# A change to a kernel

A Trainium2 kernel in raw Bass. Each change is traced through the code before it is run; then its result is given, and at the end why.

## The inputs

From the reference program:

~~~python
kernel_name = 'mk_adaln_attn_ffn_d1_seqx_r8_0e911f'
~~~

The reference program's inputs, by name, type and shape:

~~~text
x: float32 [32, 32, 128]
itok_B_0_15: int32 [32]
itok_B_0_2: int32 [32]
L0_cond_weights: float32 [16, 128, 128]
L0_cond_b: float32 [16, 128]
L0_attn_time_decay: float32 [128]
L0_attn_time_first: float32 [128]
L0_attn_time_mix_key: float32 [1, 1, 128]
L0_attn_time_mix_value: float32 [1, 1, 128]
L0_attn_time_mix_receptance: float32 [1, 1, 128]
L0_attn_w_key: float32 [128, 128]
L0_attn_w_value: float32 [128, 128]
L0_attn_w_receptance: float32 [128, 128]
L0_attn_w_output: float32 [128, 128]
L0_attn_rms_key: float32 [128]
L0_attn_rms_value: float32 [128]
L0_attn_rms_receptance: float32 [128]
L0_attn_rms_output: float32 [128]
L0_cond2_W1: float32 [128, 32]
L0_cond2_b1: float32 [32]
L0_cond2_v: float32 [32]
L0_ffn_shared_gate: float32 [128, 352]
L0_ffn_shared_up: float32 [128, 352]
L0_ffn_shared_down: float32 [352, 128]
L0_ffn_routed_gate: float32 [7, 128, 352]
L0_ffn_routed_up: float32 [7, 128, 352]
L0_ffn_routed_down: float32 [7, 352, 128]
L0_ffn_Wr: float32 [128, 7]
L0_ffn_routing_bias: float32 [7]
~~~

## The kernel

This version passes the check below. Parts that the changes do not touch are left out, as marked.

~~~python
from contextlib import ExitStack
import concourse.bass as bass
from concourse import mybir
ALU = mybir.AluOpType
ACT = mybir.ActivationFunctionType
AX_X = mybir.AxisListType.X
F32 = mybir.dt.float32
F32R = mybir.dt.float32r
BF16 = mybir.dt.bfloat16
I32 = mybir.dt.int32
P = 128
B, T, D = 32, 32, 128
SUBJECTS = 16
GATHER = {"vector": (0, 7), "scalar": (7, 13), "gpsimd": (13, 16)}
TILES = B * T // P
HALVES = 2
HB = B // HALVES
HT = TILES // HALVES
N = HB * T
TP = T + 1
HID = 352
CH = [(0, 128), (128, 128), (256, HID - 256)]
NCH = len(CH)
E_ROUTED = 7
E_ALL = E_ROUTED + 1
A_DIM = 32
GU = 2 * HID
PACK = GU + NCH * D
ROUND = 12582912.0
RMS_EPS = 1e-8
TINY = 1e-5
WIDE = 128
BIG = 1e30
COL = {n: i for i, n in enumerate(
    ["decay", "first", "mix_k", "mix_v", "mix_r", "rms_k", "rms_v", "rms_r", "rms_o"])}
def adaln_attention_ffn(nc, x, x_t, subject, prompt_type, cond, cols, attn_w, w1, b1_v,
                        router_w, router_b, experts, out):
    ctx = ExitStack()
    with ctx:
        def sb(name, shape, dt=F32):
            return ctx.enter_context(nc.sbuf_tensor(name, shape, dt))
        def sem(name):
            return ctx.enter_context(nc.semaphore(name))
        x_tok = sb("x_tok", [P, TILES, D])
        x_ch = sb("x_ch", [P, B, T])
        subj = sb("subj", [1, B], I32)
        ptype_i = sb("ptype_i", [P, TILES], I32)
        cond_w = sb("cond_w", [P, B, D + 1])
        vec = sb("vec", [P, len(COL)])
        aw = sb("aw", [P, 4, D])
        w1_sb = sb("w1_sb", [P, A_DIM])
        b1v = sb("b1v", [A_DIM, 2])
# ... lines 53 to 57 left out
        ident = sb("ident", [P, P])
        ones = sb("ones", [P, P])
        zeros = sb("zeros", [P, N], BF16)
        zero_col = sb("zero_col", [P, 1])
# ... lines 62 to 76 left out
        scan_w = sb("scan_w", [P, HB, TP])
        abs_sum = sb("abs_sum", [P, 4])
        w_mean = sb("w_mean", [P, 4])
        w_scale = sb("w_scale", [P, 4])
        w_back = sb("w_back", [P, 4])
        w_round = sb("w_round", [P, 4, D])
        w_clip = sb("w_clip", [P, 4, D])
        w_q = sb("w_q", [P, 4, D], BF16)
        h_pad = sb("h_pad", [P, HALVES, HB, TP])
        shifted = sb("shifted", [P, HALVES, 3, N])
# ... lines 87 to 114 left out
        blocks = sb("blocks", [P, HALVES, HT, P])
        y = x_ch[:].rearrange("p (h b) t -> p h (b t)", h=HALVES)
        y_hi = sb("y_hi", [P, HALVES, N], F32R)
        y_lo = sb("y_lo", [P, HALVES, N], F32R)
# ... lines 119 to 126 left out
        yw_lo = [sb(f"yw_lo{i}", [P, N], F32R) for i in range(2)]
        silu, hid = mixed[:, 0, 0:2, :], mixed[:, 1, 0:2, :]
        hid_hi = [sb(f"hid_hi{i}", [P, N], F32R) for i in range(NCH)]
        hid_lo = [sb(f"hid_lo{i}", [P, N], F32R) for i in range(NCH)]
        acc_sb = square[:, :, 0, :]
        final = weighted[:].rearrange("p h m n -> p (h m n)")[:, 0:TILES * D].rearrange(
            "p (n d) -> p n d", n=TILES)
        ps = [ctx.enter_context(nc.psum_tensor(f"ps{i}", [P, 512], F32)) for i in range(8)]
        gate_ps, up_ps, bc_ps, acc_ps = ps[0:2], ps[2:4], ps[4:6], ps[6:8]
        def tiles(ap):
            return ap.rearrange("p (n c) -> p n c", n=HT)
        def steps(ap):
            return ap.rearrange("p (b t) -> p b t", t=T)
        def lane(ap, n):
            return ap.broadcast_to([P, n])
        names = """in_subj in_xt in_vec in_aw in_small in_x in_type in_cond stored
            const_ready zeros_ready zero_ready ident_ready one_less_done decay_done log_w_ready scan_ready abs_ready
            tot_ready w_q_ready back_ready penalty_ready count_ready ptype_ready
            h_ps h_ready shift_ready mix_ready square_ready weighted_ready weighted_r weighted_t sumsq_ready
            meansq_ready rms_ready scale_ready scale_bc quant_ready proj_ready back_bc back_sb
            k_ready eps_ready val_ready newv_ready e2v_ready r_ready exp_r_ready dec_arg_ready new_arg_ready dec_ready new_ready
            old_arg_ready new_u_arg_ready e1_ready e2_ready tau_ready alpha_ready old_v_ready numerator_ready o_ready sq_o wo_ready wo_t sumsq_o meansq_o rms_o scale_o
            bc_o quant_o out_ps x2_ready x2_t_ps x2_t_ready w1_ps tanh_ready score_ps
            soft_arg exp_s blocks_ready pooled_ps y_ready y_hi_ready y_split logit_ps
            exp_l route_ready vec_step pool_step pool_in
            weight_split column_ready expert_used bc_ready yw_ready yw_hi_ready yw_split gu_ready silu_ready
            hid_ready hid_hi_ready hid_split acc_ready acc_out out_t out_ready""".split()
        s = {n: sem(n) for n in names}
        gathered = {k: sem("gathered_" + k) for k in GATHER}
        table = "a subject's number is a row of the table of subjects"
        def gather(name, engine, eng, copy, between=lambda: None):
            first, end = GATHER[name]
            eng.wait_ge(s["in_subj"], 16)
            who = [nc.values_load_multi_w_load_instructions(
                subj[0:1, half * HB + first:half * HB + end], engines=[engine], min_val=0,
                max_val=SUBJECTS - 1, skip_runtime_bounds_check_because=table)[1]
                for half in range(HALVES)]
            eng.wait_ge(s["in_cond"], 16)
            for half in range(HALVES):
                if half:
                    between()
                for k in range(end - first):
                    b = half * HB + first + k
                    copy(cond_w[:, b:b + 1, :], cond_all[:, bass.ds(who[half][k], 1), :]
                         ).then_inc(gathered[name], 1)
        expert_in = [sem(f"expert_in{b}") for b in range(2)]
        block = ctx.enter_context(nc.Block())
        @block.sync
        def _(sp):
            sp.dma_start(subj[:], subject).then_inc(s["in_subj"], 16)
            sp.dma_start(cond_all[:].rearrange("p s d -> p (s d)"), cond).then_inc(s["in_cond"], 16)
            sp.dma_start(aw[:].rearrange("p m d -> p (m d)"), attn_w).then_inc(s["in_aw"], 16)
            sp.dma_start(x_ch[:].rearrange("p b t -> p (b t)"), x_t).then_inc(s["in_xt"], 16)
            for g in range(4):
                sp.dma_start(ptype_i[32 * g:32 * g + 32, :],
                             prompt_type[g:g + 1, :].broadcast_to([32, TILES])
                             ).then_inc(s["in_type"], 16)
            sp.dma_start(x_tok[:], x.rearrange("b t d -> (b t) d").rearrange("(n p) d -> p n d", p=P)
                         ).then_inc(s["in_x"], 16)
            sp.dma_start(w1_sb[:], w1).then_inc(s["in_small"], 16)
            sp.dma_start(b1v[:], b1_v).then_inc(s["in_small"], 16)
            sp.dma_start(wr[:, 0:E_ROUTED], router_w).then_inc(s["in_small"], 16)
            sp.dma_start(rbias[:], router_b.broadcast_to([P, E_ROUTED])).then_inc(s["in_small"], 16)
            for k, (first, end) in GATHER.items():
                sp.wait_ge(gathered[k], HALVES * (end - first))
            for e in range(2):
                sp.dma_start(raw[:, e, :], experts[e]).then_inc(expert_in[e], 16)
            with sp.Fori(0, E_ALL // 2 - 1) as i:
                for b in range(2):
                    sp.wait_ge(s["weight_split"], i * 2 + (b + 1))
                    sp.dma_start(raw[:, b, :], experts[bass.ds(i * 2 + (b + 2), 1)].rearrange(
                        "e p n -> p (e n)")).then_inc(expert_in[b], 16)
            sp.wait_ge(s["out_ready"], 1)
            o_v = out.rearrange("b t d -> (b t) d").rearrange("(n p) d -> p n d", p=P)
            sp.dma_start(o_v[:, 0:HT, :], final[:, 0:HT, :]).then_inc(s["stored"], 16)
            sp.wait_ge(s["out_ready"], 2)
            sp.dma_start(o_v[:, HT:, :], final[:, HT:, :]).then_inc(s["stored"], 16)
            sp.wait_ge(s["stored"], 32)
        @block.gpsimd
        def _(pool):
            step = [0]
            def then(ins):
                step[0] += 1
                ins.then_inc(s["pool_step"], 1)
                pool.wait_ge(s["pool_step"], step[0])
# ... lines 212 to 214 left out
            pool.affine_select(out=ident[:], in_=ident[:], compare_op=ALU.not_equal, fill=1.0, base=0,
                               pattern=[[-1, P]], channel_multiplier=1).then_inc(s["ident_ready"], 1)
            pool.memset(ones[:], 1.0).then_inc(s["const_ready"], 1)
            pool.memset(zero_col[:], 0.0).then_inc(s["const_ready"], 1)
            pool.memset(wr[:, E_ROUTED:], 0.0).then_inc(s["const_ready"], 1)
            pool.memset(neg_half[:], -0.5).then_inc(s["const_ready"], 1)
            pool.memset(h_pad[:, :, :, 0:1], 0.0).then_inc(s["const_ready"], 1)
            pool.memset(k_pad[:, :, :, 0:1], 0.0).then_inc(s["const_ready"], 1)
            pool.memset(dec_pad[:, :, :, 0:1], 0.0).then_inc(s["const_ready"], 1)
            pool.memset(new_pad[:, :, :, 0:1], 0.0).then_inc(s["const_ready"], 1)
            pool.memset(newv_pad[:, :, :, 0:1], 0.0).then_inc(s["const_ready"], 1)
            pool.memset(blocks[:], 0.0).then_inc(s["const_ready"], 1)
            pool.wait_ge(s["const_ready"], 10)
            for g in range(4):
                then(pool.iota(diff[32 * g:32 * g + 32, :], pattern=[[1, T]], base=0,
                               channel_multiplier=-1, allow_small_or_imprecise_dtypes=True))
            then(pool.iota(rank[:], pattern=[[-1, E_ROUTED]], base=E_ROUTED, channel_multiplier=0,
                           allow_small_or_imprecise_dtypes=True))
            then(pool.tensor_scalar(below[:], diff[:], 0.0, None, ALU.is_le))
            then(pool.tensor_scalar(above[:], diff[:], 0.0, None, ALU.is_ge))
            then(pool.tensor_tensor(other[:], below[:], above[:], ALU.add))
            then(pool.tensor_scalar(other[:], other[:], -1.0, 2.0, ALU.mult, ALU.add))
            gather("gpsimd", mybir.EngineType.Pool, pool, pool.tensor_copy)
            pool.wait_ge(s["in_type"], 64)
            then(pool.tensor_copy(ptype[:], ptype_i[:]))
            then(pool.tensor_scalar(is_kind[:, 0, :], ptype[:], 0.0, None, ALU.is_equal))
            then(pool.tensor_scalar(is_kind[:, 1, :], ptype[:], 1.0, None, ALU.is_equal))
            then(pool.tensor_tensor(is_kind[:, 2, :], is_kind[:, 0, :], is_kind[:, 1, :], ALU.add))
            then(pool.tensor_scalar(is_kind[:, 2, :], is_kind[:, 2, :], -1.0, 1.0, ALU.mult, ALU.add))
            shape = [P, TILES, T]
            def term(dst, kind, rows):
                then(pool.tensor_tensor(dst[:], is_kind[:, kind, :].unsqueeze(2).broadcast_to(shape),
                                        rows[:].unsqueeze(1).broadcast_to(shape), ALU.mult))
# ... lines 248 to 252 left out
            pool.tensor_scalar(penalty[:], mask[:], BIG, -BIG, ALU.mult, ALU.add
                               ).then_inc(s["penalty_ready"], 1)
            for half in range(HALVES):
                pool.wait_ge(s["mix_ready"], 3 * half + 3)
# ... lines 257 to 259 left out
            for half in range(HALVES):
                pool.wait_ge(s["meansq_ready"], half + 1)
                pool.tensor_tensor(stat[:, half, 1, :], stat[:, half, 0, :], neg_half[:], ALU.pow
                                   ).then_inc(s["rms_ready"], 1)
            def minus(dst, a, b, done):
                pool.tensor_tensor(dst, a, b, ALU.subtract).then_inc(s[done], 1)
            def wkv_args(half):
                old, new = eps[:, half, :, 0:T], eps[:, half, :, 1:TP]
                pool.wait_ge(s["eps_ready"], half + 1)
                minus(steps(dec_arg[:, half, :]), old, new, "dec_arg_ready")
                minus(steps(new_arg[:, half, :]), k_pad[:, half, :, 1:TP], new, "new_arg_ready")
                pool.wait_ge(s["tau_ready"], half + 1)
                minus(steps(arg[:, half, 0, :]), old, steps(tau[:, half, :]), "old_arg_ready")
            def values(half):
                pool.wait_ge(s["new_ready"], half + 1)
                pool.wait_ge(s["val_ready"], half + 1)
                pool.tensor_tensor(newv_pad[:, half, :, 1:TP], new_pad[:, half, :, 1:TP],
                                   steps(val[:, half, :]), ALU.mult).then_inc(s["newv_ready"], 1)
                pool.wait_ge(s["e2_ready"], half + 1)
                pool.tensor_tensor(prod[:, half, 2, :], e12[:, half, 1, :], val[:, half, :], ALU.mult
                                   ).then_inc(s["e2v_ready"], 1)
            def numerator(half):
                pool.wait_ge(s["e1_ready"], half + 1)
                pool.wait_ge(s["alpha_ready"], half + 1)
                pool.tensor_tensor(steps(prod[:, half, 1, :]), steps(e12[:, half, 0, :]),
                                   alpha[:, half, :, 0:T], ALU.mult).then_inc(s["old_v_ready"], 1)
                pool.wait_ge(s["old_v_ready"], half + 1)
                pool.wait_ge(s["e2v_ready"], half + 1)
                pool.tensor_tensor(prod[:, half, 1, :], prod[:, half, 1, :], prod[:, half, 2, :],
                                   ALU.add).then_inc(s["numerator_ready"], 1)
# ... lines 290 to 299 left out
            def split(e, pair, b):
                w = raw[:, b, :]
                pool.wait_ge(expert_in[b], (pair + 1) * 16)
                pool.tensor_tensor(w_hi[b][:], w, zero_col[:].broadcast_to([P, PACK]), ALU.add).then_inc(s["pool_in"], 1)
                pool.wait_ge(s["pool_in"], e + 1)
                pool.tensor_tensor(w_lo[b][:], w, w_hi[b][:].bitcast(F32), ALU.subtract
                                   ).then_inc(s["weight_split"], 1)
# ... lines 307 to 313 left out
        def _(act):
            act.dma_start(vec[:], cols).then_inc(s["in_vec"], 16)
            act.wait_ge(s["in_vec"], 16)
            act.activation(decay[:], vec[:, 0:1], ACT.Exp).then_inc(s["decay_done"], 1)
            gather("scalar", mybir.EngineType.Activation, act,
                   lambda o, x: act.activation(o, x, ACT.Copy))
            def per_half(f):
                for half in range(HALVES):
                    f(half)
            def shift(half):
                act.wait_ge(s["h_ready"], half + 1)
                act.wait_ge(s["one_less_done"], 1)
                for m in range(3):
                    act.activation(steps(shifted[:, half, m, :]), h_pad[:, half, :, 0:T], ACT.Identity,
                                   scale=one_less[:, m:m + 1]).then_inc(s["shift_ready"], 1)
            def squares(half):
                for m in range(3):
                    act.wait_ge(s["mix_ready"], 3 * half + m + 1)
                    act.activation(square[:, half, m, :], mixed[:, half, m, :], ACT.Square
                                   ).then_inc(s["square_ready"], 1)
# ... lines 334 to 336 left out
            def backs(half):
                for m in range(3):
                    act.wait_ge(s["back_bc"], 3 * half + m + 1)
                    act.activation(back[:, half, m, :], ps[4 * half][:], ACT.Copy
                                   ).then_inc(s["back_sb"], 1)
            per_half(backs)
            def exps(half):
                act.wait_ge(s["dec_arg_ready"], half + 1)
# ... lines 345 to 356 left out
                act.activation(exp_r[:, half, :], rec[:, half, :], ACT.Exp, scale=-1.0
                               ).then_inc(s["exp_r_ready"], 1)
            per_half(exps)
            def weigh_o(half):
                act.wait_ge(s["o_ready"], half + 1)
                act.activation(square[:, half, 0, :], mixed_o[:, half, :], ACT.Square
                               ).then_inc(s["sq_o"], 1)
                act.activation(weighted[:, half, 0, :], mixed_o[:, half, :], ACT.Identity,
                               scale=vec[:, 8:9]).then_inc(s["wo_ready"], 1)
            per_half(weigh_o)
            def x2_copy(half):
                act.wait_ge(s["x2_t_ps"], half + 1)
                act.activation(x2_t[:, half, :], ps[4 * half + 1][:], ACT.Copy
                               ).then_inc(s["x2_t_ready"], 1)
            def score_tanh(half):
                act.wait_ge(s["w1_ps"], half + 1)
                act.wait_ge(s["in_small"], 64)
                act.activation(tanh_t[:, half, :], ps[4 * half + 2][0:A_DIM, :], ACT.Tanh,
                               bias=b1v[:, 0:1]).then_inc(s["tanh_ready"], 1)
            def softmax(half):
                act.wait_ge(s["soft_arg"], half + 1)
                act.activation(soft[:, half], scores[:, half], ACT.Exp).then_inc(s["exp_s"], 1)
# ... lines 379 to 384 left out
            def y_copy(half):
                act.wait_ge(s["pooled_ps"], half + 1)
                act.activation(y[:, half, :], ps[4 * half + 1][:], ACT.Copy).then_inc(s["y_ready"], 1)
                act.activation(y_hi[:, half, :], ps[4 * half + 1][:], ACT.Copy
                               ).then_inc(s["y_hi_ready"], 1)
            per_half(y_copy)
            act.activation(yw_hi[1][:], ps[5][:], ACT.Copy).then_inc(s["y_hi_ready"], 1)
            act.wait_ge(s["yw_ready"], 2)
            act.activation(gate_e[:, 1], gate_e[:, 0], ACT.Exp, scale=-1.0).then_inc(s["exp_l"], 1)
            def yw_high(n, b):
                act.wait_ge(s["yw_ready"], n + 1)
                act.activation(yw_hi[b][:], yw, ACT.Copy).then_inc(s["yw_hi_ready"], 1)
            def chunk(q, b, c):
                rows = CH[c][1]
                act.wait_ge(s["gu_ready"], q + 1)
                act.activation(silu[0:rows, b, :], gate_ps[b][0:rows, :], ACT.Silu
                               ).then_inc(s["silu_ready"], 1)
            def high(q, b, c):
                rows = CH[c][1]
                act.wait_ge(s["hid_ready"], q + 1)
                act.activation(hid_hi[c][0:rows, :], hid[0:rows, b, :], ACT.Copy
                               ).then_inc(s["hid_hi_ready"], 1)
# ... lines 407 to 410 left out
            def body(i, last):
                for u in range(4):
                    for c in range(NCH):
                        k = NCH * u + c
                        if not (last and u == 3):
                            chunk(i * (4 * NCH) + (k + 3), (k + 3) % 2, c)
                        if last and u == 3 and c == 0:
                            act.wait_ge(s["acc_ready"], 1)
                        if not (last and u == 3 and c > 0):
                            high(i * (4 * NCH) + (k + 2), k % 2, (c + 2) % NCH)
                        if c == 0 and not (last and u >= 2):
                            yw_high(i * 4 + (u + 2), u % 2)
            with act.Fori(0, E_ALL // 2 - 1) as i:
                body(i, False)
            body(E_ALL // 2 - 1, True)
            for half in range(HALVES):
                act.wait_ge(*((s["acc_ready"], 1) if half == 0 else (s["expert_used"], E_ALL)))
                act.activation(acc_sb[:, half, :], acc_ps[half][:], ACT.Copy).then_inc(s["acc_out"], 1)
        @block.vector
        def _(v):
            step = [0]
            def then(ins):
                step[0] += 1
                ins.then_inc(s["vec_step"], 1)
                v.wait_ge(s["vec_step"], step[0])
            def weight_sums():
                v.wait_ge(s["in_aw"], 16)
                v.tensor_reduce(abs_sum[:], aw[:], AX_X, ALU.add, apply_absolute_value=True
                                ).then_inc(s["abs_ready"], 1)
            def note(ins):
                step[0] += 1
                ins.then_inc(s["vec_step"], 1)
                return step[0]
            gather("vector", mybir.EngineType.DVE, v, v.tensor_copy, weight_sums)
            v.wait_ge(s["in_vec"], 16)
            v.tensor_scalar(one_less[:], vec[:, 2:5], -1.0, 1.0, ALU.mult, ALU.add
                            ).then_inc(s["one_less_done"], 1)
            v.wait_ge(s["decay_done"], 1)
            v.tensor_scalar(log_w[:], decay[:], -1.0, None, ALU.mult).then_inc(s["log_w_ready"], 1)
            v.wait_ge(s["log_w_ready"], 1)
            v.wait_ge(s["const_ready"], 10)
            then(v.tensor_scalar(scan_w[:, :, 1:TP], h_pad[:, 0, :, 0:1].broadcast_to([P, HB, T]),
                                 log_w[:, 0:1], None, ALU.add))
            v.memset(scan_w[:, :, 0:1], -BIG).then_inc(s["scan_ready"], 1)
            v.wait_ge(s["tot_ready"], 1)
            then(v.tensor_scalar(w_mean[:], ps[7][:, 0:4], 1.0 / (D * D), TINY, ALU.mult, ALU.max))
            then(v.reciprocal(w_scale[:], w_mean[:]))
            v.tensor_scalar(w_back[:], w_mean[:], 1.0 / 127.0, None, ALU.mult).then_inc(s["back_ready"], 1)
            for m in range(4):
                last = v.tensor_scalar(w_round[:, m, :], aw[:, m, :], w_scale[:, m:m + 1], ROUND,
                                       ALU.mult, ALU.add)
            then(last)
            then(v.tensor_scalar(w_clip[:], w_round[:], -ROUND, 1.0, ALU.add, ALU.min))
            v.tensor_scalar(w_q[:], w_clip[:], -1.0, None, ALU.max).then_inc(s["w_q_ready"], 1)
            def per_half(f):
                for half in range(HALVES):
                    f(half)
            def h_out(half):
                v.wait_ge(s["h_ps"], half + 1)
                v.tensor_tensor(h_pad[:, half, :, 1:TP], steps(ps[4 * half][:]),
                                cond_w[:, half * HB:(half + 1) * HB, D:D + 1].broadcast_to([P, HB, T]),
                                ALU.add).then_inc(s["h_ready"], 1)
            def mix(half):
                v.wait_ge(s["h_ready"], half + 1)
                for m in range(3):
                    v.wait_ge(s["shift_ready"], 3 * half + m + 1)
                    v.scalar_tensor_tensor(out=steps(mixed[:, half, m, :]), in0=h_pad[:, half, :, 1:TP],
                                           scalar=vec[:, 2 + m:3 + m], in1=steps(shifted[:, half, m, :]),
                                           op0=ALU.mult, op1=ALU.add).then_inc(s["mix_ready"], 1)
            def weigh(half):
                for m in range(2):
                    v.wait_ge(s["mix_ready"], 3 * half + m + 1)
                    v.tensor_scalar(weighted[:, half, m, :], mixed[:, half, m, :], vec[:, 5 + m:6 + m],
                                    None, ALU.mult).then_inc(s["weighted_ready"], 1)
            h_out(0)
            mix(0)
            h_out(1)
            weigh(0)
            mix(1)
            weigh(1)
            def mean_squares(half, n, sumsq, meansq_sem):
                v.wait_ge(sumsq[0], half + 1)
                v.tensor_scalar(stat[:, half, 0, 0:n], sumsq[1], 1.0 / D, RMS_EPS, ALU.mult, ALU.add
                                ).then_inc(meansq_sem, 1)
            def peaks(half, n, turned):
                for m in range(n // HT):
                    v.wait_ge(turned, n // HT * half + m + 1)
                    last = v.tensor_reduce(stat[:, half, 2, HT * m:HT * m + HT],
                                           tiles(ps[4 * half + 1 + m][:]), AX_X, ALU.max,
                                           apply_absolute_value=True)
                then(last)
            def scale_rows(half, n, rms_sem, back_w, done):
                st = stat[:, half]
                v.wait_ge(rms_sem, half + 1)
                then(v.tensor_tensor(st[:, 3, 0:n], st[:, 2, 0:n], st[:, 1, 0:n], ALU.mult))
                then(v.tensor_scalar(st[:, 4, 0:n], st[:, 3, 0:n], TINY, None, ALU.max))
                then(v.reciprocal(st[:, 5, 0:n], st[:, 4, 0:n]))
                v.scalar_tensor_tensor(out=st[:, 6, 0:n], in0=st[:, 1, 0:n], scalar=127.0,
                                       in1=st[:, 5, 0:n], op0=ALU.mult, op1=ALU.mult).then_inc(done, 1)
                v.tensor_tensor(st[:, 7, 0:n].rearrange("p (m n) -> p m n", n=HT),
                                st[:, 4, 0:n].rearrange("p (m n) -> p m n", n=HT), back_w,
                                ALU.mult).then_inc(done, 1)
            v.wait_ge(s["back_ready"], 1)
            for half in range(HALVES):
                mean_squares(half, 3 * HT, (s["sumsq_ready"], ps[4 * half][:, 0:3 * HT]),
                             s["meansq_ready"])
                peaks(half, 3 * HT, s["weighted_t"])
            for half in range(HALVES):
                scale_rows(half, 3 * HT, s["rms_ready"],
                           w_back[:, 0:3].unsqueeze(2).broadcast_to([P, 3, HT]), s["scale_ready"])
            def quantise(half):
                got = [0] * 3
                for m in range(4):
                    if m < 3:
                        v.wait_ge(s["scale_bc"], 3 * half + m + 1)
                        v.wait_ge(*((s["weighted_ready"], 2 * half + m + 1) if m < 2 else
                                    (s["weighted_r"], half + 1)))
                        got[m] = note(v.tensor_tensor(scaled[:, half, m, :], weighted[:, half, m, :],
                                                      ps[4 * half + 1 + m][:], ALU.mult))
                    if m:
                        v.wait_ge(s["vec_step"], got[m - 1])
                        v.tensor_scalar(quant[:, half, m - 1, :], scaled[:, half, m - 1, :], ROUND, -ROUND,
                                        ALU.add, ALU.add).then_inc(s["quant_ready"], 1)
            per_half(quantise)
            def wkv_args(half):
                v.wait_ge(s["proj_ready"], 3 * half + 1)
# ... lines 537 to 542 left out
                v.tensor_tensor_scan(eps[:, half].rearrange(flat), scan_w[:].rearrange(flat),
                                     k_pad[:, half].rearrange(flat), 0.0, ALU.add, ALU.max
                                     ).then_inc(s["eps_ready"], 1)
                v.wait_ge(s["eps_ready"], half + 1)
                old, k = eps[:, half, :, 0:T], k_pad[:, half, :, 1:TP]
                v.scalar_tensor_tensor(out=steps(tau[:, half, :]), in0=k, scalar=vec[:, 1:2], in1=old,
                                       op0=ALU.add, op1=ALU.max).then_inc(s["tau_ready"], 1)
                v.wait_ge(s["tau_ready"], half + 1)
                v.scalar_tensor_tensor(out=steps(arg[:, half, 1, :]), in0=k, scalar=vec[:, 1:2],
# ... lines 552 to 557 left out
                v.tensor_tensor(val[:, half, :], ps[4 * half + 2][:], back[:, half, 1, :], ALU.mult
                                ).then_inc(s["val_ready"], 1)
            per_half(wkv_args)
            def wkv_sums(half):
                flat = "p b t -> p (b t)"
# ... lines 563 to 583 left out
            def wkv_quotient(half, divisor):
                pr = prod[:, half]
                v.wait_ge(s["vec_step"], divisor)
                then(v.reciprocal(pr[:, 0, :], pr[:, 3, :]))
                v.wait_ge(s["numerator_ready"], half + 1)
                v.tensor_tensor(mixed_o[:, half, :], pr[:, 1, :], pr[:, 0, :], ALU.mult
                                ).then_inc(s["o_ready"], 1)
            def mean_squares_o(half):
                mean_squares(half, HT, (s["sumsq_o"], ps[4 * half][:, 0:HT]), s["meansq_o"])
            def scale_rows_o(half):
                scale_rows(half, HT, s["rms_o"], w_back[:, 3:4].unsqueeze(2).broadcast_to([P, 1, HT]),
                           s["scale_o"])
            def quantise_o(half):
                v.wait_ge(s["bc_o"], half + 1)
                then(v.tensor_tensor(scaled[:, half, 0, :], weighted[:, half, 0, :],
                                     ps[4 * half + 2][:], ALU.mult))
                v.tensor_scalar(quant[:, half, 0, :], scaled[:, half, 0, :], ROUND, -ROUND,
                                ALU.add, ALU.add).then_inc(s["quant_o"], 1)
            def residual(half):
                v.wait_ge(s["out_ps"], half + 1)
                v.wait_ge(s["in_x"], 16)
                for n in range(HT):
                    t = half * HT + n
                    last = v.scalar_tensor_tensor(out=x2[:, t, :], in0=ps[4 * half + 3][:, n * D:(n + 1) * D],
                                                  scalar=stat[:, half, 7, n:n + 1], in1=x_tok[:, t, :],
                                                  op0=ALU.mult, op1=ALU.add)
                last.then_inc(s["x2_ready"], 1)
# ... lines 611 to 621 left out
            quantise_o(1)
            v.wait_ge(s["penalty_ready"], 1)
            v.tensor_reduce(count[:], mask[:], AX_X, ALU.add).then_inc(s["count_ready"], 1)
            def soft_in(half):
                v.wait_ge(s["score_ps"], half + 1)
                for g in range(4):
                    r = slice(32 * g, 32 * g + 32)
                    last = v.tensor_tensor(scores[r, half], tiles(ps[4 * half][:])[r, :, 32 * g:32 * g + 32],
                                           penalty[r, half * HT:(half + 1) * HT, :], ALU.add)
                then(last)
                then(v.tensor_reduce(row[:, half, 0, :], scores[:, half], AX_X, ALU.max))
                v.tensor_tensor(scores[:, half], scores[:, half],
                                row[:, half, 0, :].unsqueeze(2).broadcast_to([P, HT, T]), ALU.subtract
                                ).then_inc(s["soft_arg"], 1)
            def soft_out(half):
                v.wait_ge(s["exp_s"], half + 1)
                v.wait_ge(s["count_ready"], 1)
                then(v.tensor_reduce(row[:, half, 1, :], soft[:, half], AX_X, ALU.add))
                then(v.tensor_tensor(row[:, half, 2, :], row[:, half, 1, :],
# ... lines 641 to 652 left out
            def y_low(half):
                v.wait_ge(s["y_hi_ready"], half + 1)
                v.tensor_tensor(y_lo[:, half, :], y[:, half, :], y_hi[:, half, :].bitcast(F32),
                                ALU.subtract).then_inc(s["y_split"], 1)
# ... lines 657 to 659 left out
            def over(k):
                return gt[:, k, :].unsqueeze(2).broadcast_to(wide)
# ... lines 662 to 669 left out
            v.wait_ge(s["exp_l"], 1)
            then(v.tensor_scalar(ge[:, 2], ge[:, 1], 1.0, None, ALU.add))
            then(v.reciprocal(ge[:, 3], ge[:, 2]))
            def largest(k, probs):
                then(v.tensor_reduce(gt[:, k, :], ge[:, probs], AX_X, ALU.max))
                then(v.tensor_tensor(ge[:, 4], ge[:, probs], over(k), ALU.is_equal))
                then(v.tensor_tensor(ge[:, 4], ge[:, 4], rk, ALU.mult))
                then(v.tensor_reduce(gt[:, 2 + k, :], ge[:, 4], AX_X, ALU.max))
                then(v.tensor_tensor(ge[:, 5 + 2 * k], rk, over(2 + k), ALU.is_equal))
            def route_weights():
                then(v.tensor_tensor(gt[:, 4, :], gt[:, 0, :], gt[:, 1, :], ALU.add))
                then(v.reciprocal(gt[:, 5, :], gt[:, 4, :]))
                v.tensor_tensor(gt[:, 6, :], gt[:, 0, :], gt[:, 5, :], ALU.mult)
                then(v.tensor_tensor(gt[:, 7, :], gt[:, 1, :], gt[:, 5, :], ALU.mult))
                v.tensor_tensor(ge[:, 5], ge[:, 5], over(6), ALU.mult)
                then(v.tensor_tensor(ge[:, 7], ge[:, 7], over(7), ALU.mult))
                v.tensor_tensor(route[:], ge[:, 5], ge[:, 7], ALU.add).then_inc(s["route_ready"], 1)
                v.wait_ge(s["route_ready"], 1)
            def yw_product(n, b):
                v.wait_ge(s["bc_ready"], n - 1)
                v.wait_ge(s["yw_split"], n - 1)
                v.tensor_tensor(yw, y[:, b, :], bc_ps[b][:], ALU.mult).then_inc(s["yw_ready"], 1)
            def yw_low(n, b):
                v.wait_ge(s["yw_hi_ready"], n - 1)
                v.tensor_tensor(yw_lo[b][:], yw, yw_hi[b][:].bitcast(F32), ALU.subtract
                                ).then_inc(s["yw_split"], 1)
            def product(q, b, c):
                rows = CH[c][1]
                v.wait_ge(s["silu_ready"], q + 1)
                if not isinstance(q, int) or q > 1:
                    v.wait_ge(s["hid_split"], q - 1)
                v.tensor_tensor(hid[0:rows, b, :], silu[0:rows, b, :], up_ps[b][0:rows, :], ALU.mult
                                ).then_inc(s["hid_ready"], 1)
            def low(q, b, c):
                rows = CH[c][1]
                v.wait_ge(s["hid_hi_ready"], q + 1)
                v.tensor_tensor(hid_lo[c][0:rows, :], hid[0:rows, b, :],
                                hid_hi[c][0:rows, :].bitcast(F32), ALU.subtract
                                ).then_inc(s["hid_split"], 1)
            def column(e, half):
                v.tensor_copy(route_col[:, half, :].unsqueeze(2),
                              route[:, half * HT:(half + 1) * HT, bass.ds(e - 1, 1)]
                              ).then_inc(s["column_ready"], 1)
# ... lines 713 to 737 left out
            with v.Fori(0, E_ALL // 2 - 1) as i:
                body(i, False)
            body(E_ALL // 2 - 1, True)
            for half in range(HALVES):
                v.wait_ge(s["out_t"], half + 1)
                v.tensor_tensor(final[:, half * HT:(half + 1) * HT, :], tiles(ps[half][:]),
                                x2[:, half * HT:(half + 1) * HT, :], ALU.add
                                ).then_inc(s["out_ready"], 1)
        @block.tensor
        def _(pe):
            def per_half(f):
                for half in range(HALVES):
                    f(half)
            def spread(bank, column):
                for n in range(HT):
                    last = pe.transpose(bank[:, n * P:(n + 1) * P], lane(column(n), P), ident[:])
                return last
            def keep_warm(bank, count):
                for _ in range(count):
                    pe.matmul(bank[:], zeros[:, 0:P], zeros[:], start=True, stop=True)
            pe.wait_ge(s["zeros_ready"], 1)
            keep_warm(ps[6], 18)
            pe.wait_ge(s["abs_ready"], 1)
            pe.wait_ge(s["const_ready"], 10)
            pe.matmul(ps[7][:, 0:4], ones[:], abs_sum[:], start=True, stop=True).then_inc(s["tot_ready"], 1)
            pe.wait_ge(s["in_xt"], 16)
            def cond_product(half):
                for k, (first, end) in GATHER.items():
                    pe.wait_ge(gathered[k], (half + 1) * (end - first))
                for j in reversed(range(HB)):
                    b, j0 = half * HB + j, max(0, j + 1 - WIDE // T)
                    last = pe.matmul(ps[4 * half][:, j0 * T:(j + 1) * T], cond_w[:, b, 0:D],
                                     x_ch[:, half * HB + j0:b + 1, :], start=True, stop=True)
                last.then_inc(s["h_ps"], 1)
            per_half(cond_product)
            pe.wait_ge(s["ident_ready"], 1)
            pe.wait_ge(s["back_ready"], 1)
            def sum_squares(bank, column, squares):
                for n in range(HT):
                    at = column + n
                    last = pe.matmul(bank[:, at:at + WIDE], squares[:, n * P:(n + 1) * P],
                                     ones[:, 0:WIDE], start=True, stop=True)
                return last
            def turn(half):
                for m in range(3):
                    pe.wait_ge(s["square_ready"], 3 * half + m + 1)
                    last = sum_squares(ps[4 * half], m * HT, square[:, half, m, :])
                    if m == 2:
                        last.then_inc(s["sumsq_ready"], 1)
                    pe.wait_ge(*((s["weighted_ready"], 2 * half + m + 1) if m < 2 else
                                 (s["weighted_r"], half + 1)))
                    for n in range(HT):
                        last = pe.transpose(ps[4 * half + 1 + m][:, n * P:(n + 1) * P],
                                            weighted[:, half, m, n * P:(n + 1) * P], ident[:])
                    last.then_inc(s["weighted_t"], 1)
            per_half(turn)
            def scale_out(half):
                pe.wait_ge(s["scale_ready"], 2 * half + 2)
                for m in range(3):
                    spread(ps[4 * half + 1 + m],
                           lambda n: stat[:, half, 6, m * HT + n:m * HT + n + 1]
                           ).then_inc(s["scale_bc"], 1)
            per_half(scale_out)
            def project(half):
                pe.wait_ge(s["w_q_ready"], 1)
                for m in range(3):
                    if m:
                        pe.wait_ge(s["back_sb"], 3 * half + m)
                    spread(ps[4 * half], lambda n: stat[:, half, 7, m * HT + n:m * HT + n + 1]
                           ).then_inc(s["back_bc"], 1)
                    pe.wait_ge(s["quant_ready"], 3 * half + m + 1)
                    pe.matmul(ps[4 * half + 1 + m][:], w_q[:, m, :], quant[:, half, m, :],
                              start=True, stop=True).then_inc(s["proj_ready"], 1)
            per_half(project)
            def turn_o(half):
                pe.wait_ge(s["sq_o"], half + 1)
                sum_squares(ps[4 * half], 0, square[:, half, 0, :]).then_inc(s["sumsq_o"], 1)
                pe.wait_ge(s["wo_ready"], half + 1)
                for n in range(HT):
                    last = pe.transpose(ps[4 * half + 1][:, n * P:(n + 1) * P],
                                        weighted[:, half, 0, n * P:(n + 1) * P], ident[:])
                last.then_inc(s["wo_t"], 1)
            def scale_out_o(half):
                pe.wait_ge(s["scale_o"], 2 * half + 2)
                spread(ps[4 * half + 2], lambda n: stat[:, half, 6, n:n + 1]).then_inc(s["bc_o"], 1)
            def project_o(half):
                pe.wait_ge(s["quant_o"], half + 1)
                for n in range(HT):
                    last = pe.matmul(ps[4 * half + 3][:, n * D:(n + 1) * D],
                                     quant[:, half, 0, n * P:(n + 1) * P], w_q[:, 3, :],
                                     start=True, stop=True)
                last.then_inc(s["out_ps"], 1)
            def x2_turn(half):
                pe.wait_ge(s["x2_ready"], half + 1)
                for n in range(HT):
                    last = pe.transpose(ps[4 * half + 1][:, n * P:(n + 1) * P], x2[:, half * HT + n, :],
                                        ident[:])
                last.then_inc(s["x2_t_ps"], 1)
            def score(half):
                pe.wait_ge(s["in_small"], 64)
                pe.wait_ge(s["x2_t_ready"], half + 1)
                pe.matmul(ps[4 * half + 2][0:A_DIM, :], w1_sb[:], x2_t[:, half, :], start=True, stop=True
                          ).then_inc(s["w1_ps"], 1)
            def score_rows(half):
                pe.wait_ge(s["tanh_ready"], half + 1)
                pe.matmul(ps[4 * half][:], b1v[:, 1:2].broadcast_to([A_DIM, P]), tanh_t[:, half, :],
                          start=True, stop=True).then_inc(s["score_ps"], 1)
            def pooled(half):
                pe.wait_ge(s["blocks_ready"], half + 1)
                for n in range(HT):
                    last = pe.matmul(ps[4 * half + 1][:, n * P:(n + 1) * P], x2[:, half * HT + n, :],
                                     blocks[:, half, n, :], start=True, stop=True)
                last.then_inc(s["pooled_ps"], 1)
            turn_o(0)
            scale_out_o(0)
            keep_warm(ps[7], 8)
            project_o(0)
            turn_o(1)
            x2_turn(0)
            score(0)
            scale_out_o(1)
            project_o(1)
            score_rows(0)
            x2_turn(1)
            score(1)
            score_rows(1)
            pooled(0)
            keep_warm(ps[6], 4)
            for half in range(HALVES):
                pe.matmul(acc_ps[half][:], zeros[:, 0:P], zeros[:], start=True, stop=False,
                          skip_group_check=True)
            pooled(1)
            def logits(half):
                pe.wait_ge(s["y_ready"], half + 1)
                if half == 0:
                    pe.wait_ge(s["soft_arg"], 2)
                for n in range(HT):
                    at = (half * HT + n) * E_ROUTED
                    last = pe.matmul(ps[4][:, at:at + WIDE], y[:, half, n * P:(n + 1) * P], wr[:],
                                     start=True, stop=True)
                last.then_inc(s["logit_ps"], 1)
            per_half(logits)
            def spread_route(n, half):
                pe.wait_ge(s["column_ready"], n - 1)
                spread(bc_ps[half], lambda t: route_col[:, half, t:t + 1]).then_inc(s["bc_ready"], 1)
            def three(bank, lhs, rhs, start, stop):
                for k, (a, b) in enumerate(((0, 0), (0, 1), (1, 0))):
                    last = pe.matmul(bank, lhs[a], rhs[b], start=start and k == 0, stop=stop and k == 2,
                                     skip_group_check=not start)
                return last
            def gate_up(buf, w, half, c, up_in):
                at, rows = CH[c]
                three(gate_ps[buf][0:rows, :], (w_hi[w][:, at:at + rows], w_lo[w][:, at:at + rows]),
                      (y_hi[:, half, :], y_lo[:, half, :]), True, True)
                at += HID
                three(up_ps[buf][0:rows, :], (w_hi[w][:, at:at + rows], w_lo[w][:, at:at + rows]),
                      up_in, True, True).then_inc(s["gu_ready"], 1)
            def down(w, half, c, stop):
                rows = CH[c][1]
                at = GU + c * D
                return three(acc_ps[half][:], (w_hi[w][0:rows, at:at + D], w_lo[w][0:rows, at:at + D]),
                             (hid_hi[c][0:rows, :], hid_lo[c][0:rows, :]), False, stop)
# ... lines 900 to 928 left out
            with pe.Fori(0, E_ALL // 2 - 1) as i:
                body(i, False)
            body(E_ALL // 2 - 1, True)
            def out_turn(half):
                pe.wait_ge(s["acc_out"], half + 1)
                for n in range(HT):
                    last = pe.transpose(ps[half][:, n * P:(n + 1) * P], acc_sb[:, half, n * P:(n + 1) * P],
                                        ident[:])
                last.then_inc(s["out_t"], 1)
            per_half(out_turn)
def kernel(**inputs):
    import numpy as np
# ... lines 941 to 944 left out
    def experts_of(kind):
        return np.concatenate([a["L0_ffn_shared_" + kind][None], a["L0_ffn_routed_" + kind]])
    down = experts_of("down")
    padded = np.zeros((E_ALL, NCH * P, D), down.dtype)
    padded[:, :HID] = down
    arrays = {
        "x": a["x"],
        "x_t": a["x"].reshape(B * T, D).T,
        "subject": a["itok_B_0_15"].reshape(1, B),
        "prompt_type": a["itok_B_0_2"].reshape(TILES, 4).T,
        "cond": np.concatenate([a["L0_cond_weights"], a["L0_cond_b"][:, :, None]], axis=2
                               ).transpose(1, 0, 2).reshape(D, SUBJECTS * (D + 1)),
        "cols": np.stack([a["L0_attn_" + n].reshape(D) for n in (
# ... lines 958 to 970 left out
    for name, value in arrays.items():
        value = np.ascontiguousarray(value)
        feed["in_" + name] = value
        args.append(nc.dram_tensor("in_" + name, value.shape, mybir.dt.from_np(value.dtype),
                                   kind="ExternalInput").ap())
    out = nc.dram_tensor("out_0", (B, T, D), F32, kind="ExternalOutput").ap()
# ... lines 977 to 979 left out
~~~

## The check

Each version is built for the chip and then run in the instruction-level simulator with its race detector on. The run must end, and the outputs must be finite and agree with the reference within bounds. A version can fail by a data race, a semaphore race, a deadlock, NaN or inf, wrong values, a read of memory that it has not written, or a refusal by the build. The simulator fills memory that was never written with NaN and refuses most reads of bytes that still belong to an earlier tile. The race detector takes semaphore waits and drains, with what follows from them, as order. Queue order serves between TensorE's matmuls and transposes, except in the row-tile case below; on another engine it does not order a compute instruction's write after an earlier compute instruction's read, whatever the distance. It also counts as data races, when nothing orders them, two engines on one PSUM bank and 32-partition quadrant, reads included; two matmuls from different row tiles of one tiling mode into one bank and quadrant; and two Pool instructions in which different Q7 cores both read or both write the same 16 partitions, the cores being counted from each operand's start partition. A wait on an engine's compute instruction covers its earlier compute instructions. Most reads of SBUF or PSUM bytes last written under another tensor's name are refused, padding included.

## Change 1, to the kernel above

~~~diff
--- before.py
+++ after.py
@@ -139,7 +139,7 @@
             return ap.rearrange("p (b t) -> p b t", t=T)
         def lane(ap, n):
             return ap.broadcast_to([P, n])
-        names = """in_subj in_xt in_vec in_aw in_small in_x in_type in_cond stored
+        names = """in_subj in_vec in_aw in_small in_x in_type in_cond stored
             const_ready zeros_ready zero_ready ident_ready one_less_done decay_done log_w_ready scan_ready abs_ready
             tot_ready w_q_ready back_ready penalty_ready count_ready ptype_ready
             h_ps h_ready shift_ready mix_ready square_ready weighted_ready weighted_r weighted_t sumsq_ready
@@ -154,7 +154,7 @@
         s = {n: sem(n) for n in names}
         gathered = {k: sem("gathered_" + k) for k in GATHER}
         table = "a subject's number is a row of the table of subjects"
-        def gather(name, engine, eng, copy, between=lambda: None):
+        def gather(name, engine, eng, copy):
             first, end = GATHER[name]
             eng.wait_ge(s["in_subj"], 16)
             who = [nc.values_load_multi_w_load_instructions(
@@ -163,20 +163,21 @@
                 for half in range(HALVES)]
             eng.wait_ge(s["in_cond"], 16)
             for half in range(HALVES):
-                if half:
-                    between()
                 for k in range(end - first):
                     b = half * HB + first + k
                     copy(cond_w[:, b:b + 1, :], cond_all[:, bass.ds(who[half][k], 1), :]
                          ).then_inc(gathered[name], 1)
+        in_xt = [sem(f"in_xt{h}") for h in range(HALVES)]
         expert_in = [sem(f"expert_in{b}") for b in range(2)]
         block = ctx.enter_context(nc.Block())
         @block.sync
         def _(sp):
             sp.dma_start(subj[:], subject).then_inc(s["in_subj"], 16)
             sp.dma_start(cond_all[:].rearrange("p s d -> p (s d)"), cond).then_inc(s["in_cond"], 16)
+            x_half = x_ch[:].rearrange("p (h b) t -> p h (b t)", h=HALVES)
+            sp.dma_start(x_half[:, 0, :], x_t[:, 0:N]).then_inc(in_xt[0], 16)
             sp.dma_start(aw[:].rearrange("p m d -> p (m d)"), attn_w).then_inc(s["in_aw"], 16)
-            sp.dma_start(x_ch[:].rearrange("p b t -> p (b t)"), x_t).then_inc(s["in_xt"], 16)
+            sp.dma_start(x_half[:, 1, :], x_t[:, N:]).then_inc(in_xt[1], 16)
             for g in range(4):
                 sp.dma_start(ptype_i[32 * g:32 * g + 32, :],
                              prompt_type[g:g + 1, :].broadcast_to([32, TILES])
@@ -441,7 +442,8 @@
                 step[0] += 1
                 ins.then_inc(s["vec_step"], 1)
                 return step[0]
-            gather("vector", mybir.EngineType.DVE, v, v.tensor_copy, weight_sums)
+            gather("vector", mybir.EngineType.DVE, v, v.tensor_copy)
+            weight_sums()
             v.wait_ge(s["in_vec"], 16)
             v.tensor_scalar(one_less[:], vec[:, 2:5], -1.0, 1.0, ALU.mult, ALU.add
                             ).then_inc(s["one_less_done"], 1)
@@ -452,16 +454,6 @@
             then(v.tensor_scalar(scan_w[:, :, 1:TP], h_pad[:, 0, :, 0:1].broadcast_to([P, HB, T]),
                                  log_w[:, 0:1], None, ALU.add))
             v.memset(scan_w[:, :, 0:1], -BIG).then_inc(s["scan_ready"], 1)
-            v.wait_ge(s["tot_ready"], 1)
-            then(v.tensor_scalar(w_mean[:], ps[7][:, 0:4], 1.0 / (D * D), TINY, ALU.mult, ALU.max))
-            then(v.reciprocal(w_scale[:], w_mean[:]))
-            v.tensor_scalar(w_back[:], w_mean[:], 1.0 / 127.0, None, ALU.mult).then_inc(s["back_ready"], 1)
-            for m in range(4):
-                last = v.tensor_scalar(w_round[:, m, :], aw[:, m, :], w_scale[:, m:m + 1], ROUND,
-                                       ALU.mult, ALU.add)
-            then(last)
-            then(v.tensor_scalar(w_clip[:], w_round[:], -ROUND, 1.0, ALU.add, ALU.min))
-            v.tensor_scalar(w_q[:], w_clip[:], -1.0, None, ALU.max).then_inc(s["w_q_ready"], 1)
             def per_half(f):
                 for half in range(HALVES):
                     f(half)
@@ -510,11 +502,24 @@
                 v.tensor_tensor(st[:, 7, 0:n].rearrange("p (m n) -> p m n", n=HT),
                                 st[:, 4, 0:n].rearrange("p (m n) -> p m n", n=HT), back_w,
                                 ALU.mult).then_inc(done, 1)
-            v.wait_ge(s["back_ready"], 1)
+            def quantise_weights():
+                v.wait_ge(s["tot_ready"], 1)
+                then(v.tensor_scalar(w_mean[:], ps[7][:, 0:4], 1.0 / (D * D), TINY, ALU.mult, ALU.max))
+                then(v.reciprocal(w_scale[:], w_mean[:]))
+                v.tensor_scalar(w_back[:], w_mean[:], 1.0 / 127.0, None, ALU.mult).then_inc(s["back_ready"], 1)
+                for m in range(4):
+                    last = v.tensor_scalar(w_round[:, m, :], aw[:, m, :], w_scale[:, m:m + 1], ROUND,
+                                           ALU.mult, ALU.add)
+                then(last)
+                then(v.tensor_scalar(w_clip[:], w_round[:], -ROUND, 1.0, ALU.add, ALU.min))
+                v.tensor_scalar(w_q[:], w_clip[:], -1.0, None, ALU.max).then_inc(s["w_q_ready"], 1)
             for half in range(HALVES):
                 mean_squares(half, 3 * HT, (s["sumsq_ready"], ps[4 * half][:, 0:3 * HT]),
                              s["meansq_ready"])
                 peaks(half, 3 * HT, s["weighted_t"])
+                if half == 0:
+                    quantise_weights()
+            v.wait_ge(s["back_ready"], 1)
             for half in range(HALVES):
                 scale_rows(half, 3 * HT, s["rms_ready"],
                            w_back[:, 0:3].unsqueeze(2).broadcast_to([P, 3, HT]), s["scale_ready"])
@@ -756,12 +761,9 @@
                 for _ in range(count):
                     pe.matmul(bank[:], zeros[:, 0:P], zeros[:], start=True, stop=True)
             pe.wait_ge(s["zeros_ready"], 1)
-            keep_warm(ps[6], 18)
-            pe.wait_ge(s["abs_ready"], 1)
-            pe.wait_ge(s["const_ready"], 10)
-            pe.matmul(ps[7][:, 0:4], ones[:], abs_sum[:], start=True, stop=True).then_inc(s["tot_ready"], 1)
-            pe.wait_ge(s["in_xt"], 16)
+            keep_warm(ps[6], 15)
             def cond_product(half):
+                pe.wait_ge(in_xt[half], 16)
                 for k, (first, end) in GATHER.items():
                     pe.wait_ge(gathered[k], (half + 1) * (end - first))
                 for j in reversed(range(HB)):
@@ -769,9 +771,12 @@
                     last = pe.matmul(ps[4 * half][:, j0 * T:(j + 1) * T], cond_w[:, b, 0:D],
                                      x_ch[:, half * HB + j0:b + 1, :], start=True, stop=True)
                 last.then_inc(s["h_ps"], 1)
-            per_half(cond_product)
+            cond_product(0)
+            pe.wait_ge(s["abs_ready"], 1)
+            pe.wait_ge(s["const_ready"], 10)
+            pe.matmul(ps[7][:, 0:4], ones[:], abs_sum[:], start=True, stop=True).then_inc(s["tot_ready"], 1)
+            cond_product(1)
             pe.wait_ge(s["ident_ready"], 1)
-            pe.wait_ge(s["back_ready"], 1)
             def sum_squares(bank, column, squares):
                 for n in range(HT):
                     at = column + n
@@ -791,6 +796,8 @@
                                             weighted[:, half, m, n * P:(n + 1) * P], ident[:])
                     last.then_inc(s["weighted_t"], 1)
             per_half(turn)
+            pe.wait_ge(s["meansq_ready"], 1)
+            keep_warm(ps[0], 8)
             def scale_out(half):
                 pe.wait_ge(s["scale_ready"], 2 * half + 2)
                 for m in range(3):
@@ -856,10 +863,14 @@
             x2_turn(0)
             score(0)
             scale_out_o(1)
+            keep_warm(ps[7], 5)
             project_o(1)
             score_rows(0)
+            keep_warm(ps[6], 2)
             x2_turn(1)
+            keep_warm(ps[6], 3)
             score(1)
+            keep_warm(ps[4], 4)
             score_rows(1)
             pooled(0)
             keep_warm(ps[6], 4)
~~~

### Trace

Step 1. Hunks in order.
- Names: `in_xt` leaves the `s` dictionary. `gather` loses `between`. A list `in_xt` of two semaphores is added.
- sync: the load of `x_ch` becomes two DMAs, halves 0 and 1 of `x_half`, with `in_xt[0]` and `in_xt[1]`, +16 each. `aw` loads between them.
- vector: `weight_sums()` runs after the gathers of both halves.
- vector: the `w_mean` to `w_q` block moves from before `h_out(0)` into `quantise_weights()`, called after `peaks(0)`. The wait on `back_ready` moves behind that loop.
- tensor: the first `keep_warm(ps[6], ...)` goes from 18 to 15. The `ps[7][:, 0:4]` totals matmul moves between `cond_product(0)` and `cond_product(1)`. The `back_ready` wait of the PE is removed.
- tensor: after `per_half(turn)` come a wait on `meansq_ready` 1 and `keep_warm(ps[0], 8)`. In the output phase, new warm-up matmuls write ps[7], ps[6], ps[6] and ps[4].

Step 2. Input split. `x_half` is [128, 2, 512] and `x_t[:, 0:N]` is [128, 512], so the shapes match. `cond_product(0)` reads `x_ch[:, half * HB + j0:b + 1, :]`. For j=15, j0=12 and b=15, rows 12..15; for j=8, rows 5..8; for j=0, row 0. All lie in half 0, covered by `pe.wait_ge(in_xt[0], 16)`. Half 1 reads rows 16..31 behind `in_xt[1]`. Each semaphore has a single DMA, so a value of 16 means that all data of that half has landed. No printed line still uses `s["in_xt"]`.

Step 3. Can the reordered start deadlock? PE: warm-up, `cond_product(0)` (needs `in_xt[0]` and the gathers of half 0), then `abs_ready` 1 and `const_ready` 10. Vector raises `abs_ready` after its own gathers and `in_aw`, with no wait on the PE. PE then increments `tot_ready` and runs `cond_product(1)`. Vector's `h_out(0)` needs `h_ps` 1 and `h_out(1)` needs 2, both supplied. `mean_squares(0)` needs `sumsq_ready` 1 and `peaks(0)` needs `weighted_t` 1, 2, 3, all from `turn(0)`, which no longer waits for `back_ready`. No cycle appears in the printed waits.

Step 4. Who else uses ps[7] between the totals matmul and its read? The write is `pe.matmul(ps[7][:, 0:4], ones[:], abs_sum[:], ...)`. The read is `v.tensor_scalar(w_mean[:], ps[7][:, 0:4], ...)`, now after `peaks(0)`. `turn(half)` transposes into `ps[4 * half + 1 + m][:, n * P:(n + 1) * P]`. For half 0 these are ps[1], ps[2], ps[3]. For half 1 they are ps[5], ps[6], ps[7]. At half 1, m=2, n=0 the transpose writes ps[7] columns 0..127, which include the four columns that `w_mean` needs.

Step 5. Does anything hold that transpose behind the `w_mean` read? The removed PE wait on `back_ready` used to: `w_back` follows `then(reciprocal(...))`, itself behind `then(w_mean)`. The waits left before the transpose are:
- `square_ready` 6: ACT squares mixed half 1, m=2, after `mix_ready` 6.
- `weighted_ready` 3 and 4 for m=0 and m=1: vector's `weigh(1)`.
- `weighted_r` 2: Pool, behind `pool.wait_ge(s["mix_ready"], 3 * half + 3)`, that is 6; the instruction itself is in left-out lines.

Vector order is `h_out(0)`, `mix(0)`, `h_out(1)`, `weigh(0)`, `mix(1)`, `weigh(1)`, `mean_squares(0)`, `peaks(0)`, `quantise_weights()`. Every printed source above is reached by the end of `weigh(1)`, before the `w_mean` read. Nothing printed makes PE wait on a later vector instruction here: `pe.wait_ge(s["meansq_ready"], 1)` stands after `per_half(turn)`, and even that value precedes `quantise_weights`.

Step 6. Could the reverse order exist, the read being behind the transpose? Vector's waits before the read are `weighted_t` up to 3 (half 0, m=2) and `tot_ready` 1. The half 1, m=2 transpose raises `weighted_t` to 6, which vector awaits only in `peaks(1)`, after `quantise_weights()`. The pair is unordered both ways. It is a TensorE write against a VectorE read in one bank and all four quadrants, at the same bytes. The Trainium skill, PSUM page, says that such a pair must be guarded by semaphore per bank and quadrant, and that the chip does not arbitrate it. If the transposes land first, `w_mean` would also take transposed `weighted` data instead of the sum.

Step 7. Remaining ps[0] warm-up. `keep_warm(ps[0], 8)` writes after `meansq_ready` 1, hence after vector's read of `ps[0][:, 0:3 * HT]`. The older `h_out(0)` read is covered through `h_ready` and the mix chain. ps[0] is next rewritten by `project(0)`'s `spread` before `backs` reads it. That one is sound.

Step 8. Later consumers of the moved results. `scale_rows(0)` reads `w_back` behind `v.wait_ge(s["back_ready"], 1)`. `project` waits for `w_q_ready`. PE's `scale_out` writes ps[5..7] for half 1 only at `scale_ready` 4. These reads have their writers first.

Step 9. Output-phase warm-ups.
- ps[7], 5 matmuls: issued after `scale_out_o(1)`, whose `scale_o` 4 lies behind vector's earlier use of the half 1 projections; `project_o(1)` rewrites the bank.
- ps[6], 2 then 3: behind `quant_o` 2 in `project_o(1)`, so the read in `quantise_o(1)` is over; `score(1)` writes the bank afterwards.
- ps[4], 4: the `sumsq_o` read precedes `scale_o` 4, and `score_rows(1)` writes it afterwards.

The operands `zeros` are the same BF16 tile, and the matmuls fit one bank each. Wherever code of the recurrence is left out (wkv_args, wkv_sums, exps), it is not guessed at; the finding does not depend on it.

Step 10. Weighing. The hazard on ps[7] is unordered on every schedule that the printed waits allow, and it occurs early, before the attention results. Wrong weight scales are a possible consequence, but the detector should meet the unordered accesses first. The forecast is a data race between vector's `w_mean` read and the transposes of `turn(1)`, m=2.

Verdict before the run: it fails with a data race (chance of passing: 3 in 100).

### Result

The version failed with a data race.

~~~text
PsumBankConflict: PSUM bank conflict (core 0): DVE READ(ps7) and the earlier PE WRITE(ps7) both use PSUM bank 7, partitions 0-31, and nothing orders them: the earlier instruction is PE instruction #96 and engine DVE is only synchronized with PE instructions through #72.
Prior Instruction I-1472 :  PE Matmult out=[dt.float32@ps7_set+384:[[512, 128], [1, 128]]] in=[dt.float32@ident_set:[[128, 128], [1, 128]], dt.float32@weighted_set+2944:[[3072, 128], [1, 128]]] start_tensor_calc=True stop_tensor_calc=True is_transpose=True tile_size=(128, 128) tile_position=(0, 0)  update:S[weighted_t]++1
Current Instruction I-840 : DVE TensorScalarPtr wait:S[tot_ready]>=1 out=[dt.float32@w_mean_set:[[4, 128], [1, 4]]] in=[dt.float32@ps7_set:[[512, 128], [1, 4]], 0.00006103515625, 0.00001] op0=AluOpType.mult reverse0=False op1=AluOpType.max reverse1=False apply_transpose=False is_tensor_scalar_addr=False is_scalar_tensor_tensor=False is_tensor_tensor_scan=False negate_second_output=False  update:S[vec_step]++1
Prior Instruction Traceback:
  File
~~~

## Trying a fix

Steps 4 to 6 found this. Prior I-1472, `ps7_set+384` from `weighted_set+2944`, is half 1, m=2, n=3; current I-840 is the `w_mean` read. PE #72 ends `turn(0)`; #96, 24 instructions later, ends `turn(1)`. Only the ps[7] transposes need `back_ready`.

~~~diff
--- before.py
+++ after.py
@@ -790,4 +790,6 @@
                     if m == 2:
                         last.then_inc(s["sumsq_ready"], 1)
+                    if half == 1 and m == 2:
+                        pe.wait_ge(s["back_ready"], 1)
                     pe.wait_ge(*((s["weighted_ready"], 2 * half + m + 1) if m < 2 else
                                  (s["weighted_r"], half + 1)))
~~~

`w_back` raises `back_ready` only after `then` has awaited the `w_mean` read, so all four transposes into ps[7] follow it. Vector reaches that point with `tot_ready` 1 and the signals of `turn(0)`, all raised earlier by the PE, so no cycle arises. The later warm-ups have not been reached by the check; their printed readers are ordered, but left-out readers leave a small risk. Chance of passing: 90 in 100.

The patched version passed the check.

The run confirms that the patched version passes in the simulator, later warm-ups included; it was not run on a chip. The patch cures the fault by completion order. It gives up the overlap of the ps[7] transposes with `mean_squares(0)`, `peaks(0)` and the start of `quantise_weights()`. It also waits for the reciprocal and `w_back`; a semaphore raised by the `w_mean` read itself would be enough. The individual warm-ups were not tested alone.

## Why change 1 failed

The rule is the check's own, and the PSUM page of the Trainium skill agrees: a PE write and a vector read in one bank and quadrant need order between them. Before the change, the PE waited for `back_ready`, raised after the read, before any turn. A chip could be harmed: by the page, overlap raises a collision error and returns wrong data, and if the transposes land first they replace the totals in columns 0 to 3 (not run).

The trace in hindsight. Steps 4, 5 and 6 decided it, and they hold. Step 5 names `weighted_r` 2, whose incrementing instruction stands in left-out Pool lines; only the wait on `mix_ready` is printed, and the message settles that nothing there puts the transposes behind vector's read. The added warm-ups of steps 7 and 9 are unchanged in the patched version, which passed, so for the simulator the result settles the small risk from left-out readers that the try named.

To carry over. When a PSUM read is moved later and a wait on a semaphore raised after it is removed, list every later access by another engine to that bank and 32-partition quadrant, reads included, and check that each is still ordered after the read's completion.
